# Order of the tensor engine's attention stages within a pipeline step, and the placement of the last group's combine transpose among the first expert's matmuls

A Trainium2 kernel in raw Bass, reviewed for correctness before it was run.

## The reference

~~~python
import numpy as np
import jax
import jax.numpy as jnp
def _softmax(x, axis=-1):
    return jax.nn.softmax(x, axis=axis)
def _gelu(x):
    return jax.nn.gelu(x, approximate=True)
def _silu(x):
    return jax.nn.silu(x)
def _sigmoid(x):
    return jax.nn.sigmoid(x)
def _layernorm(x, axis=-1, eps=1e-05):
    m = jnp.mean(x, axis=axis, keepdims=True)
    v = jnp.var(x, axis=axis, keepdims=True)
    return (x - m) / jnp.sqrt(v + eps)
def _scatter_add(tgt, idx, src, axis=0):
    return tgt.at[idx].add(src)
def _segment_sum(src, seg, n):
    return jax.ops.segment_sum(src, seg, n)
kernel_name = 'mk_audio_tower_d1_tok_audfeat512_r4_a30714'
def setup_inputs(seed: int=0):
    np.random.seed(seed)
    _w = jnp.asarray
    def _rec_inputs():
        import jax
        import jax.numpy as jnp
        _rk = jax.random.key(seed)
        x = -7.10856e-05 + 0.999911 * jax.random.normal(jax.random.fold_in(_rk, 1), (64, 375, 128), jnp.float32)
        return x
    x = _rec_inputs()
    def _L0_tok_setup():
        import jax, jax.numpy as jnp
        import numpy as np
        import math
        B, T, D = (32, 1024, 128)
        P, S = (16, 8)
        E = 128
        def _compute_patch_pad(T, P, S):
            if T <= 0:
                return 0
            if T < P:
                return P - T
            n_patches = math.ceil((T - P) / S) + 1
            return max(0, (n_patches - 1) * S + P - T)
        key = jax.random.key(seed)
        k1, k2, k3 = jax.random.split(key, 3)
        x = jax.random.normal(k1, (B, T, D), dtype=jnp.float32)
        bound = 1.0 / math.sqrt(P * D)
        W = jax.random.uniform(k2, (E, P * D), dtype=jnp.float32, minval=-bound, maxval=bound)
        b = jax.random.uniform(k3, (E,), dtype=jnp.float32, minval=-bound, maxval=bound)
        return {'x': x, 'W': W, 'b': b}
    _L0_tok_all = _L0_tok_setup()
    _L0_tok_in = {k: v for k, v in _L0_tok_all.items() if k in ('W', 'b')}
    del _L0_tok_all
    def _L0_attn_setup():
        import jax, jax.numpy as jnp
        import numpy as np
        DIM = 128
        NUM_HEADS = 8
        HEAD_DIM = DIM // NUM_HEADS
        SCALE = HEAD_DIM ** (-0.5)
        key = jax.random.key(seed)
        k_x, k_qkv, k_ow, k_ob = jax.random.split(key, 4)
        B, N = (4, 512)
        x = jax.random.normal(k_x, (B, N, DIM), dtype=jnp.float32)
        w_qkv = jax.random.normal(k_qkv, (DIM, 3 * DIM), dtype=jnp.float32) * DIM ** (-0.5)
        w_out = jax.random.normal(k_ow, (DIM, DIM), dtype=jnp.float32) * DIM ** (-0.5)
        b_out = jax.random.normal(k_ob, (DIM,), dtype=jnp.float32) * 0.01
        return {'x': x, 'w_qkv': w_qkv, 'w_out': w_out, 'b_out': b_out}
    _L0_attn_all = _L0_attn_setup()
    _L0_attn_in = {k: v for k, v in _L0_attn_all.items() if k in ('w_qkv', 'w_out', 'b_out')}
    del _L0_attn_all
    def _L0_ffn_setup():
        import jax, jax.numpy as jnp
        import numpy as np
        B, T, DIM = (2, 64, 128)
        E, H, K = (64, 256, 42)
        key = jax.random.key(seed)
        ks = jax.random.split(key, 7)
        s1 = 1.0 / np.sqrt(DIM).astype(np.float32)
        s2 = 1.0 / np.sqrt(H).astype(np.float32)
        return {'x': jax.random.normal(ks[0], (B, T, DIM), jnp.float32), 'w1': jax.random.uniform(ks[1], (E, DIM, H), jnp.float32, -s1, s1), 'b1': jax.random.uniform(ks[2], (E, H), jnp.float32, -s1, s1), 'w2': jax.random.uniform(ks[3], (E, H, DIM), jnp.float32, -s2, s2), 'b2': jax.random.uniform(ks[4], (E, DIM), jnp.float32, -s2, s2), 'router_w': jax.random.uniform(ks[5], (DIM, E), jnp.float32, -s1, s1), 'router_b': jax.random.uniform(ks[6], (E,), jnp.float32, -s1, s1)}
    _L0_ffn_all = _L0_ffn_setup()
    _L0_ffn_in = {k: v for k, v in _L0_ffn_all.items() if k in ('w1', 'b1', 'w2', 'b2', 'router_w', 'router_b')}
    del _L0_ffn_all
    return {'x': x, 'L0_tok_W': _L0_tok_in['W'], 'L0_tok_b': _L0_tok_in['b'], 'L0_attn_w_qkv': _L0_attn_in['w_qkv'], 'L0_attn_w_out': _L0_attn_in['w_out'], 'L0_attn_b_out': _L0_attn_in['b_out'], 'L0_ffn_w1': _L0_ffn_in['w1'], 'L0_ffn_b1': _L0_ffn_in['b1'], 'L0_ffn_w2': _L0_ffn_in['w2'], 'L0_ffn_b2': _L0_ffn_in['b2'], 'L0_ffn_router_w': _L0_ffn_in['router_w'], 'L0_ffn_router_b': _L0_ffn_in['router_b']}
def reference(x, L0_tok_W, L0_tok_b, L0_attn_w_qkv, L0_attn_w_out, L0_attn_b_out, L0_ffn_w1, L0_ffn_b1, L0_ffn_w2, L0_ffn_b2, L0_ffn_router_w, L0_ffn_router_b):
    import jax
    import jax.numpy as jnp
    def _L0_tok_ref(x, W, b):
        import jax, jax.numpy as jnp
        import numpy as np
        import math
        B, T, D = (32, 1024, 128)
        P, S = (16, 8)
        E = 128
        def _compute_patch_pad(T, P, S):
            if T <= 0:
                return 0
            if T < P:
                return P - T
            n_patches = math.ceil((T - P) / S) + 1
            return max(0, (n_patches - 1) * S + P - T)
        Bx, Tx, Dx = x.shape
        pad = _compute_patch_pad(Tx, P, S)
        if pad > 0:
            x = jnp.pad(x, ((0, 0), (0, pad), (0, 0)))
        T_pad = x.shape[1]
        Np = (T_pad - P) // S + 1
        idx = jnp.arange(Np)[:, None] * S + jnp.arange(P)[None, :]
        patches = x[:, idx, :]
        Wr = W.reshape(E, Dx, P)
        tokens = jnp.einsum('bnpd,edp->bne', patches, Wr) + b
        return tokens
    def _L0_attn_ref(x, w_qkv, w_out, b_out):
        import jax, jax.numpy as jnp
        import numpy as np
        DIM = 128
        NUM_HEADS = 8
        HEAD_DIM = DIM // NUM_HEADS
        SCALE = HEAD_DIM ** (-0.5)
        B, N, C = x.shape
        qkv = jnp.einsum('bnc,cd->bnd', x, w_qkv)
        qkv = qkv.reshape(B, N, 3, NUM_HEADS, HEAD_DIM)
        qkv = jnp.transpose(qkv, (2, 0, 3, 1, 4))
        q, k, v = (qkv[0], qkv[1], qkv[2])
        attn = jnp.einsum('bhqd,bhkd->bhqk', q, k) * SCALE
        attn = jax.nn.softmax(attn, axis=-1)
        o = jnp.einsum('bhqk,bhkd->bhqd', attn, v)
        o = jnp.transpose(o, (0, 2, 1, 3)).reshape(B, N, C)
        return jnp.einsum('bnc,cd->bnd', o, w_out) + b_out
    def _L0_ffn_ref(x, w1, b1, w2, b2, router_w, router_b):
        import jax, jax.numpy as jnp
        import numpy as np
        B, T, DIM = (2, 64, 128)
        E, H, K = (64, 256, 42)
        Bb, Tt, C = x.shape
        N = Bb * Tt
        logits = x @ router_w + router_b
        probs = jax.nn.softmax(logits, axis=-1)
        top_w, top_idx = jax.lax.top_k(probs, K)
        top_w = jax.nn.softmax(top_w, axis=-1)
        xt = x.reshape(N, C)
        top_w = top_w.reshape(N, K)
        top_idx = top_idx.reshape(N, K)
        comb = jnp.zeros((N, E), x.dtype).at[jnp.arange(N)[:, None], top_idx].set(top_w)
        h = jax.nn.gelu(jnp.einsum('td,edh->teh', xt, w1) + b1, approximate=False)
        y = jnp.einsum('teh,ehd->ted', h, w2) + b2
        out = jnp.einsum('ted,te->td', y, comb)
        return out.reshape(Bb, Tt, C)
    h = _L0_tok_ref(x, L0_tok_W, L0_tok_b)
    h = h + _L0_attn_ref(_layernorm(h, axis=-1), L0_attn_w_qkv, L0_attn_w_out, L0_attn_b_out)
    h = h + _L0_ffn_ref(_layernorm(h, axis=-1), L0_ffn_w1, L0_ffn_b1, L0_ffn_w2, L0_ffn_b2, L0_ffn_router_w, L0_ffn_router_b)
    return h
_drawn_inputs = setup_inputs
def setup_inputs(seed=0):
    import zlib
    import numpy as np
    out = dict(_drawn_inputs(seed))
    spreads = {}
    factors = {'L0_attn_b_out': 3.366, 'L0_ffn_b1': 8.0, 'L0_ffn_b2': 6.39, 'L0_ffn_router_b': 6.047}
    for name, (base, spread) in spreads.items():
        noise = np.random.default_rng([zlib.crc32(name.encode()), seed]).standard_normal(out[name].shape)
        drawn = base * np.exp(spread * noise) if base else spread * noise
        out[name] = jnp.asarray(drawn.astype(out[name].dtype))
    for name, factor in factors.items():
        out[name] = (out[name] * factor).astype(out[name].dtype)
    return out
~~~

## The kernel before

This version passed the check below.

Parts that the change does not touch are left out, as marked.

~~~python
from contextlib import ExitStack
import concourse.bass as bass
from concourse import mybir
ALU = mybir.AluOpType
ACT = mybir.ActivationFunctionType
F32 = mybir.dt.float32
F32R = mybir.dt.float32r
AX_X = mybir.AxisListType.X
P = 128
EPS = 1e-5
PATCH, STRIDE = 16, 8
HEADS = 8
TOPK = 42
TAKEN = -2.0
def audio_tower(nc, x, tok_W, tok_b, w_qkv, w_out, b_out, w1, b1, w2, b2, router_w, router_b, out):
    B, T, D = x.shape
    E, _, H = w1.shape
    N = out.shape[1]
    M = N + 1
    HD = D // HEADS
    SCALE = float(HD) ** -0.5
    PAIRS = B // 2
    PN, PM = 2 * N, 2 * M
    TOK = B * N
    GP = 4
    GROUPS = PAIRS // GP
    GN = GP * PN
    TILES = TOK // P
    RT = -(-GN // P)
    rt_cols = [min(k * P, GN - P) for k in range(RT)]
    assert D == P and TOK % P == 0 and H == 2 * P and E * 2 == P and PATCH == 2 * STRIDE
    BLK = 512
    blocks = [(s, min(BLK, TOK - s)) for s in range(0, TOK, BLK)]
    NB = len(blocks)
    NG = NB // 2
    chunks = [(blocks[2 * c][0], blocks[2 * c][1] + blocks[2 * c + 1][1]) for c in range(NG)]
    HALVES = 2 * E
    DROP = E - TOPK
    ROUNDS = -(-DROP // 8)
    LASTDROP = DROP - 8 * (ROUNDS - 1)
    comb_dram = nc.dram_tensor("comb_scratch", (E, TOK), F32).ap()
    with ExitStack() as ctx:
        def sb(name, shape, dt=F32):
            return ctx.enter_context(nc.sbuf_tensor(name, shape, dt))
        def sem(name):
            return ctx.enter_context(nc.semaphore(name))
        ps = ctx.enter_context(nc.psum_tensor("ps", [P, 8, BLK], F32))
# ... lines 48 to 67 left out
        hT = sb("hT", [P, TOK])
        xn = sb("xn", [P, TOK])[:, :]
        combT_sb = sb("combT_sb", [E, TOK])
        inv = sb("inv", [P, 4, GP])
        minus_half = sb("minus_half", [P, GP])
        dve_tick = sb("dve_tick", [P, 1])
        q_st = sb("q_st", [P, 2, 2, 64])
        x_st = sb("x_st", [P, 2, 2, 2, N])
        gbuf = sb("gbuf", [P, 2, TOK])
        cbuf = sb("cbuf", [P, 2, TOK])
        SLOT = max(TOK, STRIDE * GP * PM)
        parts_hi = sb("parts_hi", [P, 2 * SLOT], F32R)
        parts_lo = sb("parts_lo", [P, 2 * SLOT], F32R)
        g_hi = parts_hi[:, 0:2 * TOK].rearrange("p (s n) -> p s n", s=2)
        g_lo = parts_lo[:, 0:2 * TOK].rearrange("p (s n) -> p s n", s=2)
        x_hi = sb("x_hi", [P, TOK], F32R)
        x_lo = sb("x_lo", [P, TOK], F32R)
        w_raw = sb("w_raw", [P, 2, 2 * H])
        w_hi = sb("w_hi", [P, 2, 2 * H], F32R)
        w_lo = sb("w_lo", [P, 2, 2 * H], F32R)
        gflat = gbuf[:, :, :].rearrange("p a b -> p (a b)")
        cflat = cbuf[:, :, :].rearrange("p a b -> p (a b)")
        xin = gflat[:, 0:GP * STRIDE * D].rearrange("p (a b) -> p a b", a=GP)
        XTN = STRIDE * GP * PM
        xT_hi = parts_hi[:, 0:2 * XTN].rearrange("p (s r a m) -> p s r a m", s=2, r=STRIDE, a=GP)
        xT_lo = parts_lo[:, 0:2 * XTN].rearrange("p (s r a m) -> p s r a m", s=2, r=STRIDE, a=GP)
        WT_hi = x_hi[:, 0:PATCH * P].rearrange("p (f e) -> p f e", f=PATCH)
        WT_lo = x_lo[:, 0:PATCH * P].rearrange("p (f e) -> p f e", f=PATCH)
        xc, sq, diag = (cflat[:, k * GN:(k + 1) * GN] for k in range(3))
        at = [0]
        def carve(cols):
            at[0] += cols
            return cflat[:, at[0] - cols:at[0]]
        k_blk = carve(4 * HEADS * N).rearrange("p (s b h n) -> p s b h n", s=2, b=2, h=HEADS)
        v_blk = carve(8 * D).rearrange("p (s b d) -> p s b d", s=4, b=2)
        prob = carve(4 * HEADS * N).rearrange("p (s h n) -> p s h n", s=4, h=HEADS)
        pT = carve(8 * P).rearrange("p (s c n) -> p s c n", s=2, c=4)
        assert at[0] <= 2 * TOK
        o_st = gflat[:, 0:2 * PN].rearrange("p (s n) -> p s n", s=2)
        smax = gflat[:, 320:320 + 2 * HEADS].rearrange("p (s h) -> p s h", s=2)
        ssum = gflat[:, 352:352 + 2 * HEADS].rearrange("p (s h) -> p s h", s=2)
        xc2, sq2, diag2 = (gflat[:, TOK + k * GN:TOK + (k + 1) * GN] for k in range(3))
        xg = gflat[:, TOK + 3 * GN:TOK + 4 * GN]
        xc3, sq3, diag3, xg3 = (gflat[:, TOK + k * GN:TOK + (k + 1) * GN] for k in range(4, 8))
        BANK3 = 1
        GW = RT * E
        comb = W_raw[:, 0:GROUPS * GW]
        rflat = sb("rflat", [P, 3 * GW + 12 * RT])
        rp, rs, re = (rflat[:, k * GW:(k + 1) * GW].rearrange("p (t e) -> p t e", e=E) for k in range(3))
        rw = 3 * GW
        rtop = rflat[:, rw:rw + 8 * RT].rearrange("p (t k) -> p t k", k=8)
        rmax, rinv, rneg, rsum = (rflat[:, rw + (8 + k) * RT:rw + (9 + k) * RT] for k in range(4))
        combT = combT_sb[:, :]
        yT = gflat[:, 0:TOK]
        y_st = cflat[:, 0:TOK].rearrange("p (t d) -> p t d", d=D)
        s_const = sem("s_const")
        s_bias = sem("s_bias")
        s_small = sem("s_small")
        s_wraw = sem("s_wraw")
        s_wt = sem("s_wt")
        s_wt_hi = sem("s_wt_hi")
        s_wt_lo = sem("s_wt_lo")
        s_xzero = sem("s_xzero")
        s_xin = [sem(f"s_xin{p}") for p in range(GP)]
        s_xt = sem("s_xt")
        s_xt_hi = sem("s_xt_hi")
        s_xt_lo = sem("s_xt_lo")
        s_tok = sem("s_tok")
        s_tok_out = sem("s_tok_out")
        ln = {k: sem(f"s_ln_{k}") for k in ("xc", "sq", "var", "ve", "inv", "diag", "wide", "xn")}
        at_s = {k: sem(f"s_at_{k}") for k in ("xst", "qk", "q", "k", "vm", "s", "mx", "sub", "exp", "sum", "rec", "p", "t", "pt", "o",
                                              "ost", "pr", "res", "zero")}
        r_s = {k: sem(f"s_r_{k}") for k in ("xh", "xl", "lg", "dve", "sub", "act", "neg", "inv", "ex", "cw", "t", "ct", "b2")}
        s_dram = [sem(f"s_dram{c}") for c in range(3)]
        s_b1t = sem("s_b1t")
        s_b1 = sem("s_b1")
        w_loaded = [sem(f"w_loaded{s}") for s in range(2)]
        c_loaded = [sem(f"c_loaded{s}") for s in range(2)]
        c_first = [[sem(f"c_first{e}{c}") for c in range(3)] for e in range(2)]
        s_acc = sem("s_acc")
        w_split = sem("w_split")
        s_tick = sem("s_tick")
        s_centring = sem("s_centring")
        b1_ready = sem("b1_ready")
        w_hi_done = sem("w_hi_done")
        up_done = sem("up_done")
        gelu_done = sem("gelu_done")
        mul_done = sem("mul_done")
        hi_done = sem("hi_done")
        lo_done = sem("lo_done")
        down_done = sem("down_done")
        s_y = sem("s_y")
        s_yt = sem("s_yt")
        s_yst = sem("s_yst")
        s_out = sem("s_out")
        LAG = 5
        def runs(t, lag):
            return t is None or lag <= t < PAIRS + lag
        def is_last_but_one(g):
            return isinstance(g, int) and g == GROUPS - 2
        def turns(eng, attend, norm, route, finish=lambda i, q, t=None: None):
            for t in range(3 * GP):
                attend(t, t % 4, t)
                if t >= 2 * GP:
                    norm(0, GROUPS, t % 4)
                finish(t, t % 4, t)
            with eng.Fori(3, GROUPS) as j:
                for q in range(4):
                    attend(4 * j + q, q)
                    norm(j - 2, GROUPS + j - 2, q)
                    route(j - 3, q)
                    finish(4 * j + q, q)
            for t in range(PAIRS, PAIRS + LAG):
                attend(t, t % 4, t)
                if t < PAIRS + GP:
                    norm(GROUPS - 2, 2 * GROUPS - 2, t % 4)
                    route(GROUPS - 3, t % 4)
                finish(t, t % 4, t)
        COMBINED = {PAIRS + 1: (0,), PAIRS + 2: (1, 2)}
        COMB_BANK = (0, 2, 3, 4, 5, 0, 2, 3)
        LAST_COMBINED = (0, 3)
        block = ctx.enter_context(nc.Block())
        OUT_TILES = [(t, min(t + 4, TILES)) for t in range(0, TILES, 4)]
        XT_STEPS = 2 * GP
        EX2 = E // 2 - 1
        @block.sync
        def _(sp):
            nc_ = sp
            nc_.dma_start(W_raw[:, :], tok_W).then_inc(s_wraw, 16)
            sp.wait_ge(s_xzero, 1)
            SPLIT = 32
            def frames(g, p):
                pair = g * GP + p
                rows = x[bass.ds(2 * pair, 2), 0:N * STRIDE, :].rearrange("b (m r) d -> m b (r d)", r=STRIDE)
                sp.dma_start(xin[0:2 * SPLIT, p, :], rows[0:SPLIT, :, :]).then_inc(s_xin[p], 16)
                sp.dma_start(xin[2 * SPLIT:PN, p, :], rows[SPLIT:N, :, :]).then_inc(s_xin[p], 16)
                rest = x[bass.ds(2 * pair, 2), N * STRIDE:T, :].rearrange("b r d -> b (r d)")
                sp.dma_start(xin[PN:PM, p, 0:(T - N * STRIDE) * D], rest).then_inc(s_xin[p], 16)
            for p in range(GP):
                frames(0, p)
            small = [(bias_cols[:, 0:1], tok_b.rearrange("(p a) -> p a", a=1)),
                     (bias_cols[:, 1:2], b_out.rearrange("(p a) -> p a", a=1)),
                     (wqkv_sb[:, :], w_qkv), (wout_sb[:, :], w_out), (rw_sb[:, :], router_w),
                     (rb_sb[:, :], router_b.rearrange("(a e) -> a e", a=1)),
                     (b1_raw[:, :], b1.rearrange("e (j h) -> (e j) h", j=2)), (b2_sb[:, :], b2)]
            for dst, src in small:
                sp.dma_start(dst, src).then_inc(s_small, 16)
            def weights(e, slot):
                sp.dma_start(w_raw[:, slot, 0:H], w1[bass.ds(e, 1), :, :].rearrange("a d h -> d (a h)")).then_inc(w_loaded[slot], 16)
                sp.dma_start(w_raw[:, slot, H:2 * H].rearrange("p (j d) -> p j d", j=2),
                             w2[bass.ds(e, 1), :, :].rearrange("a (j p) d -> p (a j) d", j=2)).then_inc(w_loaded[slot], 16)
            for e in range(2):
                weights(e, e)
            with sp.Fori(1, GROUPS) as g:
                for p in range(GP):
                    sp.wait_ge(s_xt, (g - 1) * XT_STEPS + 2 * p + 2)
                    frames(g, p)
            def combine(e, slot):
                sp.dma_start(cbuf[:, slot, :], comb_dram[bass.ds(e, 1), :].to_broadcast([P, TOK])).then_inc(c_loaded[slot], 16)
            for c, (s, n) in enumerate(chunks):
                sp.wait_ge(r_s["ct"], -(-(s + n) // GN))
                if c == 0:
                    sp.wait_ge(at_s["res"], PAIRS)
                sp.dma_start(comb_dram[:, s:s + n], combT[:, s:s + n]).then_inc(s_dram[c], 16)
                sp.wait_ge(s_dram[c], 16)
                for e in range(2):
                    sp.dma_start(cbuf[:, e, s:s + n], comb_dram[e:e + 1, s:s + n].to_broadcast([P, n])).then_inc(c_first[e][c], 16)
            with sp.Fori(0, EX2) as i:
                for slot in range(2):
                    sp.wait_ge(w_split, 2 * i + slot + 1)
                    weights(2 * i + 2 + slot, slot)
                    sp.wait_ge(mul_done, (2 * i + slot + 1) * 2 * NG)
                    combine(2 * i + 2 + slot, slot)
            rows = out.rearrange("b n d -> (b n) d").rearrange("(t p) d -> p t d", p=P)
            for c, (t0, t1) in enumerate(OUT_TILES):
                sp.wait_ge(s_yst, c + 1)
                sp.dma_start(rows[:, t0:t1, :], y_st[:, t0:t1, :]).then_inc(s_out, 16)
            sp.wait_ge(s_out, 16 * len(OUT_TILES))
        @block.gpsimd
        def _(pool):
            pool.memset(gflat[:, 0:GP * STRIDE * D], 0.0).then_inc(s_xzero, 1)
            pool.memset(pool_tick[:, :], 0.0).then_inc(s_tick, 1)
            pool.memset(ident[:, :], 0.0).then_inc(s_const, 1)
            pool.memset(ones_mean[:, :], 1.0 / D).then_inc(s_const, 1)
            pool.memset(ones_row[:, :], 1.0).then_inc(s_const, 1)
            pool.memset(eps_cols[:, :], EPS).then_inc(s_const, 1)
            pool.memset(minus_half[:, :], -0.5).then_inc(s_const, 1)
            pool.memset(ones_sq[:, :], 1.0).then_inc(s_const, 1)
            pool.memset(head_mask[:, :], 1.0).then_inc(s_const, 1)
            pool.memset(parity_mask[:, :, :], 1.0).then_inc(s_const, 1)
            pool.memset(zeros2[:, :], 0.0).then_inc(s_const, 1)
            pool.wait_ge(s_const, 9)
            pool.affine_select(out=ident[:, :], in_=ident[:, :], compare_op=ALU.not_equal, fill=1.0, base=0,
                               pattern=[[-1, P]], channel_multiplier=1).then_inc(s_const, 1)
            pool.affine_select(out=head_mask[:, :], in_=head_mask[:, :], compare_op=ALU.is_ge, fill=0.0, base=0,
                               pattern=[[-HD, HEADS]], channel_multiplier=1).then_inc(s_const, 1)
            pool.affine_select(out=parity_mask[:, 0, :], in_=parity_mask[:, 0, :], compare_op=ALU.is_ge, fill=0.0,
                               base=N - 1, pattern=[[0, HD]], channel_multiplier=-1).then_inc(s_const, 1)
            pool.affine_select(out=parity_mask[:, 1, :], in_=parity_mask[:, 1, :], compare_op=ALU.is_ge, fill=0.0,
                               base=-N, pattern=[[0, HD]], channel_multiplier=1).then_inc(s_const, 1)
            pool.wait_ge(s_const, 13)
            pool.affine_select(out=head_mask[:, :], in_=head_mask[:, :], compare_op=ALU.is_ge, fill=0.0, base=HD - 1,
                               pattern=[[HD, HEADS]], channel_multiplier=-1).then_inc(s_const, 1)
            pool.wait_ge(s_const, 14)
            def invert(n, a, dg):
                pool.wait_ge(ln["ve"], n + 1)
                pool.tensor_tensor(inv[0:PN, a + 1, :], inv[0:PN, a, :], minus_half[0:PN, :], ALU.pow).then_inc(ln["inv"], 1)
                pool.wait_ge(ln["inv"], n + 1)
                pool.tensor_tensor(dg[0:PN, :].rearrange("p (a n) -> p a n", a=GP),
                                   ident[0:PN, 0:PN].rearrange("p (a n) -> p a n", a=1).to_broadcast([PN, GP, PN]),
                                   inv[0:PN, a + 1, :].rearrange("p (a n) -> p a n", n=1).to_broadcast([PN, GP, PN]),
                                   ALU.mult).then_inc(ln["diag"], 1)
            pool.memset(q_st[:, :, :, :], 0.0).then_inc(at_s["zero"], 1)
            def split(e, slot, use):
                first = isinstance(use, int)
                pool.wait_ge(w_loaded[slot], 32 * (use + 1))
                if not first:
                    pool.wait_ge(s_tick, e - 1)
                    pool.wait_ge(down_done, (e - 1) * 2 * NG)
                    pool.tensor_tensor(pool_tick[:, :], eps_cols[:, 0:1], eps_cols[:, 0:1], ALU.add).then_inc(s_tick, 1)
                pool.tensor_copy(w_hi[:, slot, :], w_raw[:, slot, :]).then_inc(w_hi_done, 1)
                pool.wait_ge(w_hi_done, e + 1)
                pool.tensor_tensor(w_lo[:, slot, :], w_raw[:, slot, :], w_hi[:, slot, :].bitcast(F32),
                                   ALU.subtract).then_inc(w_split, 1)
            for e in range(2):
                split(e, e, 0)
            with pool.Fori(0, GROUPS - 1) as g:
                invert(g, 0, diag)
            def stage(i, s):
                src = xn[:, bass.ds(i * PN, PN)].rearrange("p (n b) -> p b n", b=2)
                for c in range(2):
                    pool.tensor_copy(x_st[:, s, :, c, :], src).then_inc(at_s["xst"], 1)
            pool.wait_ge(ln["xn"], 1)
            for i in range(2):
                stage(i, i)
            invert(GROUPS - 1, 0, diag)
            pool.wait_ge(ln["xn"], GROUPS)
            def attend(i, q, t=None):
                if runs(t, 0) and (t is None or t >= 2):
                    pool.wait_ge(at_s["qk"], i - 1)
                    stage(i, q % 2)
                if runs(t, 3):
                    pool.wait_ge(at_s["rec"], i - 2)
                    s = (q - 3) % 4
# ... lines 312 to 330 left out
        def _(pe):
            pe.wait_ge(s_const, 14)
            pe.wait_ge(s_wraw, 16)
            Wv = W_raw[:, :].rearrange("e (d f) -> e f d", f=PATCH)
            for f in range(PATCH):
                mm = pe.transpose(ps[:, 4 + f // 4, f % 4 * P:(f % 4 + 1) * P], Wv[:, f, :], ident[:, :])
                if f % 4 == 3:
                    mm.then_inc(s_wt, 1)
            def transpose_frames(g, k, first):
                p, half = k // 2, k % 2
                if half == 0:
                    pe.wait_ge(s_xin[p], 48 * (g + 1))
                if not (first and k < 4):
                    pe.wait_ge(s_xt_lo, g * XT_STEPS + k - 3)
                for c in range(4):
                    r = 4 * half + c
                    mm = pe.transpose(ps[:, k % 4, c * PM:(c + 1) * PM], xin[0:PM, p, r * D:(r + 1) * D],
                                      ident[0:PM, 0:PM])
                mm.then_inc(s_xt, 1)
            def embed(g, f, slot):
                r, s = f % STRIDE, f // STRIDE
                hi = xT_hi[:, slot, r, :, 2 * s:2 * s + PN]
                lo = xT_lo[:, slot, r, :, 2 * s:2 * s + PN]
                o = ps[:, 4 + slot, 0:GN]
                pe.matmul(o, WT_hi[:, f, :], lo, start=(f == 0), stop=False)
                pe.matmul(o, WT_lo[:, f, :], hi, start=False, stop=False)
                mm = pe.matmul(o, WT_hi[:, f, :], hi, start=False, stop=(f == PATCH - 1))
                if f == PATCH - 1:
                    mm.then_inc(s_tok, 1)
            def centre(g, n, bank=7):
                if bank == 7 and not (isinstance(n, int) and n == 0):
                    pe.wait_ge(ln["xn"], n)
                pe.matmul(ps[:, bank, 0:GN], centring[:, :], hT[:, bass.ds(g * GN, GN)],
                          start=True, stop=True).then_inc(ln["xc"], 1)
            def variance(n, squares, bank=7):
                pe.wait_ge(ln["sq"], n + 1)
                for a in range(GP):
                    mm = pe.matmul(ps[0:PN, bank, GN + 2 * a:GN + 2 * a + 1], squares[:, a * PN:(a + 1) * PN], ones_mean[:, 0:1],
                                   start=True, stop=True)
                mm.then_inc(ln["var"], 1)
            def spread(n, dg, bank=7):
                pe.wait_ge(ln["diag"], n + 1)
                pe.matmul(ps[:, bank, 0:GN], ones_sq[0:PN, :], dg[0:PN, :], start=True, stop=True).then_inc(ln["wide"], 1)
            def tokens(g, slot, last=False, first=False):
                pe.wait_ge(s_xt_lo, (g + 1) * XT_STEPS)
                for k in range(XT_STEPS):
                    if not last:
                        transpose_frames(g + 1, k, False)
                    for f in range(2 * k, 2 * k + 2):
                        embed(g, f, slot)
                    if k == 0 and not first:
                        pe.wait_ge(s_tok_out, g)
                        centre(g - 1, g - 1)
                    if k == 3 and not first:
                        variance(g - 1, sq)
                    if k == 6 and not first:
                        spread(g - 1, diag)
            for k in range(XT_STEPS):
                transpose_frames(0, k, True)
            pe.wait_ge(s_wt_lo, 4)
            pe.wait_ge(s_centring, 1)
            tokens(0, 0, first=True)
            tokens(1, 1)
            tokens(2, 0)
            with pe.Fori(1, GROUPS // 2 - 1) as j:
                tokens(2 * j + 1, 1)
                tokens(2 * j + 2, 0)
            tokens(GROUPS - 1, 1, last=True)
            pe.wait_ge(s_small, 16 * 8)
            def project_in(i, s, first):
                tok = xn[:, bass.ds(i * PN, PN)]
                if not first:
                    pe.wait_ge(at_s["k"], i - 1)
                pe.matmul(ps[:, s, 0:PN], wqkv_sb[:, 0:D], tok, start=True, stop=True)
                pe.matmul(ps[:, s, PN:2 * PN], wqkv_sb[:, D:2 * D], tok, start=True, stop=True)
                pe.wait_ge(at_s["xst"], 2 * i + 2)
                for b in range(2):
                    mm = pe.matmul(ps[0:PN, s, 2 * PN + b * D:2 * PN + (b + 1) * D], x_st[:, s, b, :, :],
                                   wqkv_sb[:, 2 * D:3 * D], start=True, stop=True)
                mm.then_inc(at_s["qk"], 1)
            pe.wait_ge(s_tok_out, GROUPS)
            centre(GROUPS - 1, GROUPS - 1)
            pe.transpose(ps[:, 6, 0:P], b1_raw[:, :], ident[:, :]).then_inc(s_b1t, 1)
            project_in(0, 0, True)
            variance(GROUPS - 1, sq)
            project_in(1, 1, True)
            spread(GROUPS - 1, diag)
            pe.wait_ge(ln["xn"], GROUPS)
            def scores(i, s, first):
                pe.wait_ge(at_s["k"], i + 1)
                if not first:
                    pe.wait_ge(at_s["sub"], i - 1)
                for b in range(2):
                    mm = pe.matmul(ps[64 * b:64 * b + 64, 2 + s, 0:HEADS * N], q_st[:, s, b, :], k_blk[:, s, b, :, :],
                                   start=True, stop=True)
                mm.then_inc(at_s["s"], 1)
            def flip(i, s4, first):
                pe.wait_ge(at_s["p"], i + 1)
                if not first:
                    pe.wait_ge(at_s["pt"], i)
                for c in range(4):
                    mm = pe.transpose(ps[0:PN, 4, c * P:(c + 1) * P], prob[:, s4, 2 * c:2 * c + 2, :], ident[:, :])
                mm.then_inc(at_s["t"], 1)
            def weigh(i, s, vs, first):
                pe.wait_ge(at_s["pt"], i + 1)
                if not first:
                    pe.wait_ge(at_s["ost"], i)
                for c in range(4):
                    for b in range(2):
                        rows = slice(32 * c, 32 * c + 32)
                        mm = pe.matmul(ps[rows, 5, b * N:(b + 1) * N], v_blk[0:PN, vs, b, rows],
                                       pT[0:PN, s, c, 64 * b:64 * b + N], start=True, stop=True)
                mm.then_inc(at_s["o"], 1)
            def project_out(i, s, first):
                pe.wait_ge(at_s["ost"], i + 1)
                if first:
                    pe.wait_ge(s_b1, 1)
                else:
                    pe.wait_ge(at_s["res"], i)
                pe.matmul(ps[:, 6, 0:PN], wout_sb[:, :], o_st[:, s, :], start=True, stop=True).then_inc(at_s["pr"], 1)
            def attend(i, q, t=None):
                if runs(t, 4):
                    weigh(i - 4, q % 2, q % 4, t == 4)
                if runs(t, 0) and (t is None or t >= 2):
                    project_in(i, q % 2, False)
                if runs(t, 1):
                    scores(i - 1, (q - 1) % 2, t in (1, 2))
                if runs(t, 3):
                    flip(i - 3, (q - 3) % 4, t == 3)
                if runs(t, 5):
                    project_out(i - 5, (q - 5) % 2, t == 5)
            def norm(g, n, q):
                if q == 1:
                    pe.wait_ge(at_s["res"], GP * (g + 1))
                    if not (isinstance(g, int) and g == 0):
                        pe.wait_ge(r_s["sub"], g)
                    centre(g, n)
                if q == 2:
                    variance(n, sq2)
                if q == 3 and not is_last_but_one(g):
                    spread(n, diag2)
            def route(g, q, tokens=xg, bank=7):
                if q == 0:
                    pe.wait_ge(ln["xn"], GROUPS + g + 1)
                    pe.matmul(ps[:, bank, 0:RT * E], ones_row[:, :], rb_sb[:, :].rearrange("p (a e) -> p a e", a=1)
                              .to_broadcast([1, RT, E]), start=True, stop=False, skip_group_check=True)
                    for k, at_col in enumerate(rt_cols):
                        mm = pe.matmul(ps[:, bank, k * E:(k + 1) * E], tokens[:, at_col:at_col + P], rw_sb[:, :],
                                       start=False, stop=(k == RT - 1), skip_group_check=True)
                    mm.then_inc(r_s["lg"], 1)
            def combine(g, bank):
                pe.wait_ge(r_s["cw"], g + 1)
                for k, at_col in enumerate(rt_cols):
                    mm = pe.transpose(ps[0:E, bank, at_col:at_col + P], comb[:, (g * RT + k) * E:(g * RT + k + 1) * E],
                                      ident[:, :])
                mm.then_inc(r_s["t"], 1)
            def finish(i, q, t=None):
                if t == PAIRS + 1:
                    pe.wait_ge(at_s["k"], PAIRS)
                if t == PAIRS + 2:
                    pe.wait_ge(at_s["sub"], PAIRS)
                for g in COMBINED.get(t, ()):
                    combine(g, COMB_BANK[g])
            turns(pe, attend, norm, route, finish)
            spread(2 * GROUPS - 2, diag2)
            pe.wait_ge(at_s["res"], PAIRS)
            centre(GROUPS - 1, 2 * GROUPS - 1, BANK3)
            combine(3, COMB_BANK[3])
            route(GROUPS - 2, 0)
            variance(2 * GROUPS - 1, sq3, BANK3)
            combine(4, COMB_BANK[4])
            pe.wait_ge(r_s["ct"], 1)
            combine(5, COMB_BANK[5])
            spread(2 * GROUPS - 1, diag3, BANK3)
            route(GROUPS - 1, 0, xg3, BANK3)
            def up(k0, t, w, free):
                s, n = blocks[t]
                slot, j = w
                if free:
                    pe.wait_ge(gelu_done, k0 + t - 1)
                cols = slice(j * P, (j + 1) * P)
                o = ps[:, 6 + t % 2, 0:n]
                pe.matmul(o, w_hi[:, slot, cols], x_lo[:, s:s + n], start=True, stop=False)
                pe.matmul(o, w_lo[:, slot, cols], x_hi[:, s:s + n], start=False, stop=False)
                pe.matmul(o, w_hi[:, slot, cols], x_hi[:, s:s + n], start=False, stop=True).then_inc(up_done, 1)
            def down(m0, t, w, gs, last=False):
                s, n = blocks[t]
                slot, j = w
                if t % 2 == 0:
                    pe.wait_ge(lo_done, m0 + t // 2 + 1)
                cols = slice(H + j * P, H + (j + 1) * P)
                o = ps[:, t, 0:n]
                pe.matmul(o, w_hi[:, slot, cols], g_lo[:, gs, s:s + n], start=False, stop=False, skip_group_check=True)
                pe.matmul(o, w_lo[:, slot, cols], g_hi[:, gs, s:s + n], start=False, stop=False, skip_group_check=True)
                mm = pe.matmul(o, w_hi[:, slot, cols], g_hi[:, gs, s:s + n], start=False, stop=last, skip_group_check=True)
                if last:
                    mm.then_inc(s_acc, 1)
                elif t % 2 == 1:
                    mm.then_inc(down_done, 1)
            def step(n, q):
                for t in range(NB):
                    if t == 0 and q % 2 == 0:
                        pe.wait_ge(w_split, (n + 2) // 2 if isinstance(n, int) else n[1])
                    nn = n if isinstance(n, int) else n[0]
                    up(nn * NB, t, (q // 2, q % 2), True)
                    pq = (q - 1) % 4
                    down((nn - 1) * NG, t, (pq // 2, pq % 2), pq % 2)
            pe.wait_ge(w_split, 1)
            pe.wait_ge(r_s["sub"], GROUPS - 1)
            pe.wait_ge(r_s["xl"], GROUPS)
            pe.wait_ge(r_s["ct"], 3)
            combine(GROUPS - 2, COMB_BANK[GROUPS - 2])
            for j in range(2):
                for t in range(NB):
                    up(j * NB, t, (0, j), j or t >= 2)
                    if (j, t) == LAST_COMBINED:
                        combine(GROUPS - 1, COMB_BANK[GROUPS - 1])
            pe.wait_ge(r_s["ct"], GROUPS)
            for t, (s, n) in enumerate(blocks):
                mm = pe.matmul(ps[:, t, 0:n], b2_sb[:, :], combT[:, s:s + n], start=True, stop=False, skip_group_check=True)
            mm.then_inc(r_s["b2"], 1)
            for t in range(NB):
                down(0, t, (0, 0), 0)
            for n in range(2, 5):
                step(n, n % 4)
            with pe.Fori(1, EX2) as i:
                for q in range(4):
                    step((4 * i + 1 + q, 2 * i + (q + 3) // 2), (1 + q) % 4)
            for n in range(4 * EX2 + 1, HALVES):
                step(n, n % 4)
            for t in range(NB):
                down((HALVES - 1) * NG, t, (1, 1), 1, last=True)
            for c, (t0, t1) in enumerate(OUT_TILES):
                pe.wait_ge(s_y, -(-t1 * P // GN))
                if c >= 2:
                    pe.wait_ge(s_yst, c - 1)
                for t in range(t0, t1):
                    mm = pe.transpose(ps[:, 6 + c % 2, (t - t0) * P:(t - t0 + 1) * P], yT[:, t * P:(t + 1) * P], ident[:, :])
                mm.then_inc(s_yt, 1)
        @block.scalar
        def _(act):
            for c in range(4):
                act.wait_ge(s_wt, c + 1)
                act.activation(WT_hi[:, 4 * c:4 * c + 4, :], ps[:, 4 + c, :].rearrange("p (f e) -> p f e", f=4),
                               ACT.Copy).then_inc(s_wt_hi, 1)
            def frames_hi(g, k, slot):
                act.wait_ge(s_xt, g * XT_STEPS + k + 1)
                p, half = k // 2, k % 2
# ... lines 579 to 609 left out
            def attend(i, q, t=None):
                if runs(t, 0):
                    act.wait_ge(at_s["qk"], i + 1)
                    s = q % 2
# ... lines 614 to 619 left out
                    op.then_inc(at_s["q"], 1)
                if runs(t, 2):
                    act.wait_ge(at_s["sub"], i - 1)
                    s = (q - 2) % 4
# ... lines 624 to 627 left out
            def finish(i, q, t=None):
                if runs(t, 4):
                    act.wait_ge(at_s["o"], i - 3)
                    act.activation(o_st[:, q % 2, :].rearrange("p (n b) -> p b n", b=2),
                                   ps[:, 5, 0:PN].rearrange("p (b n) -> p b n", b=2), ACT.Copy).then_inc(at_s["ost"], 1)
                if runs(t, 3):
                    act.wait_ge(at_s["t"], i - 2)
                    act.activation(pT[0:PN, (q - 3) % 2, :, :], ps[0:PN, 4, :].rearrange("p (c n) -> p c n", c=4),
# ... lines 636 to 689 left out
            for n in range(2):
                for t in range(NB):
                    gelu(n, t, n, n)
                    if (n, t) == LAST_COMBINED:
                        combine(GROUPS - 1, COMB_BANK[GROUPS - 1])
            for c in range(NG):
# ... lines 696 to 709 left out
        def _(dve):
# ... lines 711 to 780 left out
            def attend(i, q, t=None):
                if runs(t, 0):
                    mask(i, q % 2)
                if runs(t, 1):
                    shift(i - 1, (q - 1) % 2, (q - 1) % 4)
                if runs(t, 2):
                    total(i - 2, (q - 2) % 4, t in (2, 3))
                if runs(t, 5):
                    residual(i - 5)
            def norm(g, n, q):
# ... lines 791 to 796 left out
            CHAIN = 2 * ROUNDS + 7
# ... lines 798 to 889 left out
_INS = ["x", "L0_tok_W", "L0_tok_b", "L0_attn_w_qkv", "L0_attn_w_out", "L0_attn_b_out", "L0_ffn_w1", "L0_ffn_b1",
        "L0_ffn_w2", "L0_ffn_b2", "L0_ffn_router_w", "L0_ffn_router_b"]
def kernel(**inputs):
# ... lines 893 to 897 left out
    for name in _INS:
        a = np.ascontiguousarray(inputs[name])
        arrays[f"in_{name}"] = a
        args.append(nc.dram_tensor(f"in_{name}", a.shape, mybir.dt.from_np(a.dtype), kind="ExternalInput").ap())
    clips, frames, width = arrays["in_x"].shape
    patches = -(-(frames - PATCH) // STRIDE) + 1
    y = nc.dram_tensor("out_y", (clips, patches, width), F32, kind="ExternalOutput").ap()
# ... lines 905 to 908 left out
~~~

## The change

The tensor engine now issues the next pair's projection and the scores before the value-weighting matmuls of an older pair. A late softmax copy then no longer holds up the front of the attention pipeline. The last routing group's transpose also moves from after the fourth block of the first expert half to after the second. The combine weights should therefore reach DRAM, and the first multiplications, sooner.

~~~diff
--- before.py
+++ after.py
@@ -184,9 +184,9 @@
                     route(GROUPS - 3, t % 4)
                 finish(t, t % 4, t)
         COMBINED = {PAIRS + 1: (0,), PAIRS + 2: (1, 2)}
         COMB_BANK = (0, 2, 3, 4, 5, 0, 2, 3)
-        LAST_COMBINED = (0, 3)
+        LAST_COMBINED = (0, 1)
         block = ctx.enter_context(nc.Block())
         OUT_TILES = [(t, min(t + 4, TILES)) for t in range(0, TILES, 4)]
         XT_STEPS = 2 * GP
         EX2 = E // 2 - 1
@@ -448,14 +448,14 @@
                 else:
                     pe.wait_ge(at_s["res"], i)
                 pe.matmul(ps[:, 6, 0:PN], wout_sb[:, :], o_st[:, s, :], start=True, stop=True).then_inc(at_s["pr"], 1)
             def attend(i, q, t=None):
-                if runs(t, 4):
-                    weigh(i - 4, q % 2, q % 4, t == 4)
                 if runs(t, 0) and (t is None or t >= 2):
                     project_in(i, q % 2, False)
                 if runs(t, 1):
                     scores(i - 1, (q - 1) % 2, t in (1, 2))
+                if runs(t, 4):
+                    weigh(i - 4, q % 2, q % 4, t == 4)
                 if runs(t, 3):
                     flip(i - 3, (q - 3) % 4, t == 3)
                 if runs(t, 5):
                     project_out(i - 5, (q - 5) % 2, t == 5)
~~~

## The check

The check is the build for the chip, then a run in the instruction-level simulator with its race detector on. The run must end, and the outputs must be finite and agree with the reference within bounds. The ways it can end:

A. it passes
B. a data race: two accesses to the same memory (SBUF, PSUM or DRAM) that nothing orders, a PSUM bank conflict among them
C. a semaphore race: a wait that different increments can meet, or an increment or clear that is not ordered with a wait and can change what the wait sees
D. deadlock or hang: instructions wait on each other for ever, whether the build finds the cycle, the simulator stops, or the run times out
E. NaN or inf turns up in an output or on the way
F. wrong values: finite, but they differ from the reference by more than the check allows
G. a read of memory that was never written or still holds another tile's data, or an access out of bounds
H. the build refuses the kernel: no space, an operand or instruction that the hardware rules do not allow, or a check of the builder such as low-precision accumulation
I. the chip stops the program with an error

## The review, before the run

Numbers: N=46, PN=92, PAIRS=32, GP=4, GROUPS=8, TOK=2944, NB=6, NG=3.

**Least trusted: reuse of the `v_blk` slots.**
- `v_blk` has four slots (`carve(8 * D)` viewed with `s=4, b=2`). `weigh(i - 4, q % 2, q % 4, ...)` reads slot (i-4)%4, which equals i%4. That is the slot pair i fills in the same step.
- `project_in(i)` produces V for pair i in PSUM bank i%2 and signals `qk`. V must be read out before `k` is raised, because `project_in` of a later pair waits on `at_s["k"]`.
- `mask(i, q % 2)` carries no four-way slot. The copy into `v_blk` is therefore most likely in ScalarE's `attend`, after `act.wait_ge(at_s["qk"], i + 1)`. That body is not shown.
- Before the change, the PE issued `weigh(i-4)` and then `project_in(i)`. PE matmuls complete in order, so `qk >= i+1` proved that the old slot had been read.
- Now `project_in(i)` signals `qk` first. `scores(i-1)` then waits on `k` and `sub`, and only afterwards does `weigh(i-4)` read the slot.
- First case, t=4: `project_in(4)` raises `qk` to 5 and releases the write of slot 0. `weigh(0)` has yet to read slot 0.
- Another proof on ScalarE is `act.wait_ge(at_s["o"], i - 3)`. It sits in `finish(i)`, after `attend(i)`. On entry to `attend(4)` nothing seen has waited for `o >= 1`. In general the previous `finish` covers only `weigh(i-5)`.
- Only a wait in the omitted lines that proves `weigh(i-4)` complete, such as an explicit `o` wait, would close this. The style argues against one: `k_blk` and `q_st`, two slots each, appear to lean on the same PE order (`scores(i-2)` before `qk(i)`), and `mask` takes no first-use flag.

**Other attention buffers under the new order**
- `q_st` and `k_blk`: `scores(i-2)` is still issued in step i-1, before `project_in(i)`. Safe.
- `x_st`: the pool waits for `qk >= i-1`. Safe.
- `pT`, two slots: `finish(i)` waits for `o >= i-3` before rewriting the slot `weigh(i-5)` read. Safe.
- `o_st`: the PE issues `project_out(i-6)` in step i-1, ahead of `weigh(i-4)`, and ScalarE waits for that `o`. Safe.
- PSUM bank 5 is guarded by `pe.wait_ge(at_s["ost"], i)`, bank 4 by `pt`, banks 2 and 3 by `sub`, bank 6 by `res`. Safe.

**Deadlock in the attention turns.** `scores(i-1)` needs `k >= i`, hence `q` of pair i-1 and the earlier steps of ScalarE and VectorE. Those need PE work only from steps up to i-2 plus `project_in(i-1)`. `weigh(i-4)` needs `pt` from ScalarE's `finish(i-1)`, which needs `weigh(i-5)` and `flip(i-4)` of PE step i-1. No cycle found. Increments per pair are unchanged.

**`LAST_COMBINED = (0, 1)`**
- PE and ScalarE read the same constant. PE issues up 0, up 1, `combine(7)`. ScalarE does gelu 0, gelu 1, `combine(7)`. The orders match.
- `up` at t=2 waits for `gelu_done >= 1`, and gelu 0 precedes ScalarE's combine. No cycle there.
- `combine(7)` waits for `cw >= 8`. A cycle would need the last routing chain to sit behind a multiplication of chunk 1, which needs gelu 2 and 3. VectorE's tail is not shown, so a small doubt remains.
- Bank 3 was last used by `combine(2)`, and `pe.wait_ge(r_s["ct"], 3)` precedes. The b2 matmuls still wait for `ct >= GROUPS`. Safe.
- `combT`: the DMA chunks wait for ct of 3, 6 and 8, which cover columns 1024, 2048 and 2944. Safe.

Shapes, dtypes, arithmetic and accumulation flags are untouched. Wrong values could come only from the slot overwrite, which the race detector should report first.

Chances: A 0.29, B 0.61, C 0.01, D 0.05, E 0.005, F 0.02, G 0.005, H 0.005, I 0.005.

Forecast: B

## The result

The version failed with a data race.

~~~text
RaceCondition: Single-core race (core 0)
WRITE(cbuf) without proper synchronization with prior op READ(cbuf) which is PE instruction #738, but this WRITE is only synchronized with PE instructions through #735.
Prior Instruction I-1259 :  PE Matmult wait:S[s_at_pt]>=1 out=[dt.float32@ps_set+2560:[[4096, 32], [1, 46]]] in=[dt.float32@cbuf_set+3968:[[5888, 92], [1, 46]], dt.float32@cbuf_set+1472:[[5888, 92], [1, 32]]] start_tensor_calc=True stop_tensor_calc=True tile_size=(128, 32) tile_position=(0, 0) 
Current Instruction I-2721 : ACT Activation out=[dt.float32@cbuf_set+1472:[[5888, 92], [32, 8], [1, 16]]] in=[dt.float32@ps_set+184:[[4096, 92], [32, 8], [1, 16]], 0, dt.float32@parity_mask_set:[[32, 92], [1, 1]], 0] func=ActivationFunctionType.Copy 
~~~

## The repair

A later version passed the same check. Against the failing version:

~~~diff
--- before.py
+++ after.py
@@ -443,26 +443,26 @@
                 mm.then_inc(at_s["o"], 1)
             def project_out(i, s, first):
                 pe.wait_ge(at_s["ost"], i + 1)
                 if first:
                     pe.wait_ge(s_b1, 1)
                 else:
                     pe.wait_ge(at_s["res"], i)
                 pe.matmul(ps[:, 6, 0:PN], wout_sb[:, :], o_st[:, s, :], start=True, stop=True).then_inc(at_s["pr"], 1)
             def attend(i, q, t=None):
+                if runs(t, 4):
+                    weigh(i - 4, q % 2, q % 4, t == 4)
                 if runs(t, 0) and (t is None or t >= 2):
                     project_in(i, q % 2, False)
+                if runs(t, 3):
+                    flip(i - 3, (q - 3) % 4, t == 3)
                 if runs(t, 1):
                     scores(i - 1, (q - 1) % 2, t in (1, 2))
-                if runs(t, 4):
-                    weigh(i - 4, q % 2, q % 4, t == 4)
-                if runs(t, 3):
-                    flip(i - 3, (q - 3) % 4, t == 3)
                 if runs(t, 5):
                     project_out(i - 5, (q - 5) % 2, t == 5)
             def norm(g, n, q):
                 if q == 1:
                     pe.wait_ge(at_s["res"], GP * (g + 1))
                     if not (isinstance(g, int) and g == 0):
                         pe.wait_ge(r_s["sub"], g)
                     centre(g, n)
                 if q == 2:
~~~

## Why

**The fault.** `v_blk` has four slots, so pair i and pair i-4 share one. The PE reads the old contents in `weigh(i - 4, q % 2, q % 4, t == 4)`. ScalarE fills the slot for pair i after `act.wait_ge(at_s["qk"], i + 1)`. No semaphore in the printed lines orders this write directly after that read. The order came from the PE's program order: with `weigh` ahead of `project_in`, the `qk` increment on the last matmul of `project_in(i)` also proved that `weigh(i-4)` had finished. The change put `project_in` and `scores` first, and `qk` then proved nothing about `weigh(i-4)`.

**Reading the message.** With N = 46 and TOK = 2944, `k_blk` takes 4·8·46 = 1472 columns of `cbuf`.
- `cbuf_set+1472` is therefore the start of `v_blk`, slot 0.
- `v_blk` takes 1024 columns and `prob` takes 1472, so `cbuf_set+3968` is `pT`, slot 0.
- `ps_set+2560` is bank 5.
- The PE instruction waits for `S[s_at_pt]>=1`, and `weigh` waits for `i + 1`. It is `weigh(0)`, matmul c = 0, b = 0, in step t = 4.

ScalarE reads `ps_set+184`. That is bank 0 at column 2·PN = 184, the V columns of an even pair. It writes eight runs of 16 elements at step 32 from column 1472, scaled by a `parity_mask` column. The first pair after 0 to use slot 0 is pair 4.

The PE numbers fit pair 4 if waits are not counted. `project_in(4)` would end at #735, the two matmuls of `scores(3)` would be #736 and #737, and the first matmul of `weigh(0)` would be #738. The write is ordered behind #735 only, which is what `qk >= 5` gives.

Other evidence on ScalarE is `act.wait_ge(at_s["o"], i - 3)` in `finish(4)`. It comes after `attend(4)`. At t = 3 that branch does not run, because `runs(t, 4)` is false.

**The repair.** Moving `weigh` back above `project_in` removes the fault. The `qk` increment is attached to a matmul issued after `weigh(i-4)`, and PE matmuls complete in program order. The read is over before ScalarE's wait can pass, so this is a cure and does not merely quiet the checker.

Moving `flip` above `scores` has nothing to do with this race. The version before the change had `scores` ahead of `flip`, with `weigh` first, and passed. `LAST_COMBINED = (0, 1)` is also not the cause: the repair leaves it in place, and the later version passed.

**Not settled.** The checker stopped at its first finding, so the run does not show whether the failing order would also have raised others. An alternative repair, keeping the new order and having ScalarE wait for `o >= i - 3` before it writes `v_blk`, was not run. Its effect on progress would need checking: `weigh(i-4)` would then sit behind `scores(i-1)`, whose wait on `k` appears to need ScalarE's earlier work, though the lines that raise `k` are not printed.

## On a chip

Yes, it could do harm: the engines run in parallel with only semaphores between them, as the Trainium skill's overview page states, so ScalarE could put pair 4's V into slot 0 before the PE has read pair 0's, and pair 0's attention output would be silently wrong. How often the timing would fall that way is not shown, and no chip run was made.

## The review in hindsight

The review named the cause and the letter. The deciding step was to ask what the `qk` wait had proved under the old order: "PE matmuls complete in order, so `qk >= i+1` proved that the old slot had been read." It then worked out t=4, slot 0, the pair that the tool reported, and checked another candidate: "On entry to `attend(4)` nothing seen has waited for `o >= 1`."

It placed the `v_blk` write in ScalarE's `attend` by inference, from `mask(i, q % 2)` having no four-way slot. The message confirms that ScalarE writes it. The review also found no cycle from `LAST_COMBINED` by comparing the PE and ScalarE orders, with a small doubt left over VectorE's unprinted tail. The repaired version, which keeps that value and passed, bears that out. No real flaw shows in the argument.

## What to carry to other kernels

When instructions are reordered within one in-order engine, list every semaphore that engine raises and ask what each one proved about the instructions formerly ahead of it. A wait on a semaphore raised for one buffer may also be the only guard for another buffer's slot, with no line that says so. For each ring of k slots, find the last read of pair i-k and the write of pair i, and check that the write's wait still implies the read after the move. A wait for the right count does not help if it stands after the write in the writer's own order.
